# A change to a kernel

A Trainium2 kernel in Tile for eight cores. Each change is traced through the code before it is run; then its result is given, and at the end why.

## The inputs

From the reference program:

~~~python
kernel_name = 'mk_perceiver_d1_seqx_r2_02f293'
~~~

The reference program's inputs, by name, type and shape, before any split over the cores:

~~~text
x: bfloat16 [16, 64, 512]
ctx_768: bfloat16 [16, 512, 384]
L0_xattn_Wq: bfloat16 [512, 512]
L0_xattn_Wk: bfloat16 [384, 512]
L0_xattn_Wv: bfloat16 [384, 512]
L0_xattn_Wo: bfloat16 [512, 512]
L0_xattn_bo: bfloat16 [512]
L0_attn_Wq: bfloat16 [512, 512]
L0_attn_Wk: bfloat16 [512, 512]
L0_attn_Wv: bfloat16 [512, 512]
L0_attn_Wf: bfloat16 [16, 512]
L0_attn_Wg1: bfloat16 [32, 512]
L0_attn_Wg2: bfloat16 [512, 32]
L0_attn_ln_w: bfloat16 [512]
L0_attn_Wo: bfloat16 [512, 512]
L0_ffn_gate_w: bfloat16 [512, 8]
L0_ffn_w1: bfloat16 [8, 512, 2048]
L0_ffn_b1: bfloat16 [8, 2048]
L0_ffn_w2: bfloat16 [8, 2048, 512]
L0_ffn_b2: bfloat16 [8, 512]
~~~

## The kernel

This version passes the check below. Parts that the changes do not touch are left out, as marked.

~~~python
import numpy as np
import ml_dtypes
from concourse import bass, libnrt, mybir
from concourse import replica_groups as RG
from concourse.expressions import smin
BF = mybir.dt.bfloat16
F32 = mybir.dt.float32
I32 = mybir.dt.int32
U32 = mybir.dt.uint32
F16 = mybir.dt.float16
AF = mybir.ActivationFunctionType
OP = mybir.AluOpType
AX = mybir.AxisListType
ET = mybir.EngineType
CORES = ("core_a", "core_b", "hbm")
C0 = 320
PIECES = ((0, 2), (2, 4))
OB = 448
YW = OB + 1152
def input_shard_spec():
    return {
        "x": (CORES, None, None),
        "ctx_768": (CORES, None, None),
        "L0_ffn_w1": (CORES, None, None),
        "L0_ffn_w2": (CORES, None, None),
        "L0_ffn_b1": (CORES, None),
        "L0_attn_Wq": (CORES, None),
        "L0_attn_Wk": (CORES, None),
        "L0_attn_Wv": (CORES, None),
        "L0_attn_Wo": (CORES, None),
    }
def _consts():
    idx = np.arange(128)
    ustrict = (idx[:, None] < idx[None, :]).astype(np.float32)
    e64 = np.zeros((128, 64), np.float32)
    e64[idx, idx % 64] = 1.0
    e0 = e64.copy()
    e0[:, 0] = 0.0
    packed = np.concatenate([ustrict, np.ones((128, 128), np.float32), e64, e0], axis=1)
    return packed.astype(ml_dtypes.bfloat16)
def kernel(tc, ins, outs):
    nc = tc.nc
    V, S, G, PE, SY = nc.vector, nc.scalar, nc.gpsimd, nc.tensor, nc.sync
    out = outs[0].rearrange("b s d -> (b s) d")
    from contextlib import ExitStack
    ctx = ExitStack()
    with ctx:
        cp = ctx.enter_context(tc.sbuf_pool(name="persist", bufs=1))
        wk = ctx.enter_context(tc.sbuf_pool(name="work", bufs=2))
        order = ctx.enter_context(ExitStack())
# ... lines 51 to 54 left out
        iota_d = nc.inline_tensor(np.tile(np.arange(1, 1025, dtype=np.float16), (128, 1)), name="iotac")
        io8_d = nc.inline_tensor(np.tile(np.arange(8, dtype=np.uint32), (128, 1)), name="iota8")
        cst = cp.tile([128, pk.shape[1]], BF, name="cst")
        idt = cp.tile([128, 128], BF, name="idt")
        id_d = nc.inline_tensor(np.eye(128, dtype=np.float32).astype(ml_dtypes.bfloat16), name="identc")
        ident = idt[:, :]
        ustr = cst[:, 0:128]
        ones = cst[:, 128:256]
        e64 = cst[:, 256:320]
        e0 = cst[:, 320:384]
        iota = cp.tile([128, 1024], F16, name="iota")
        io8 = cp.tile([128, 8], U32, name="io8")
        NG = 1024 + 64
        gwall = ab.tile([128, 8, NG], BF, name="gwall")
        xall = cp.tile([128, 8, 512], BF, name="xall")
        mall = cp.tile([128, 8, 16], BF, name="mall")
        PW = [128 * (p[1] - p[0]) for p in PIECES]
        NP = len(PIECES)
        yall = [cp.tile([128, 8, w], BF, name=f"yall{i}") for i, w in enumerate(PW)]
        fall = [cp.tile([128, 8, w], BF, name=f"fall{i}") for i, w in enumerate(PW)]
        cc = ctx.enter_context(tc.collective(
            replica_groups=[list(range(8))], sems=3 + 2 * NP,
            shared_outs=[gwall[:], xall[:], mall[:]] + [t[:] for t in yall + fall]))
        ctxn = ab.tile([128, 8, 384], BF, name="ctxn")
        wkt = ab.tile([128, 3, 512], BF, name="wkt")
        wvt = ab.tile([128, 3, 512], BF, name="wvt")
        wqt = ab.tile([128, 4, 512], BF, name="wqt")
        wot = ab.tile([128, 4, 512], BF, name="wot")
        bot = ab.tile([1, 512], BF, name="bot")
        xb = cp.tile([128, 512], BF, name="xb")
        gwn = [ab.tile([128, 512], BF, name=f"gwn{i}") for i in range(2)]
        wfg = ab.tile([48, 512], BF, name="wfg")
        wg2 = ab.tile([128, 4, 32], BF, name="wg2")
        lnb = ab.tile([128, 512], BF, name="lnb")
        gatew = cp.tile([128, 4, 8], BF, name="gatew")
        gater = cp.tile([128, 8], BF, name="gater")
        b1n = cp.tile([16, 128], BF, name="b1n")
        b2n = cp.tile([8, 512], BF, name="b2n")
        w1 = cp.tile([128, 4, 2048], BF, name="w1")
        w2 = cp.tile([128, 16, 512], BF, name="w2")
        yT = cp.tile([128, 4, YW], BF, name="yT")
# ... lines 96 to 98 left out
        S.dma_start(out=ctxn[:, 0:4, :], in_=cin[0].rearrange("(p n) d -> p n d", n=4))
        SY.dma_start(out=wkt[:], in_=ins["L0_xattn_Wk"].rearrange("(k p) f -> p k f", p=128))
        S.dma_start(out=ctxn[:, 4:8, :], in_=cin[1].rearrange("(p n) d -> p n d", n=4))
# ... lines 102 to 111 left out
        pid = nc.sync.partition_id()
# ... lines 113 to 119 left out
        SY.dma_start(out=b2n[:], in_=ins["L0_ffn_b2"][:, :])
        SY.dma_start(out=iota[:], in_=iota_d[:, :])
        SY.dma_start(out=io8[:], in_=io8_d[:, :])
        nhalf = cp.tile([128, 16], F32, name="nhalf")
        zer = cp.tile([128, 128], BF, name="zer")
        V.memset(zer[:], 0.0)
        zmov = zer[:, 0:1].to_broadcast([128, 512])
        G.memset(nhalf[:], -0.5)
        G.memset(yT[:, :, C0:C0 + 128], 0.0)
        G.memset(yT[:, :, OB + 1024:YW], 0.0)
        def rsqrt(o, var, n=1):
            G.tensor_tensor(out=o, in0=var, in1=nhalf[:, 0:n], op=OP.pow)
        def stats(src, eps, nm):
            st = wk.tile([128, 6], F32, name="st" + nm)
            mv = wk.tile([128, 2], F32, name="mv" + nm)
            ve = wk.tile([128, 1], F32, name="ve" + nm)
            rs = wk.tile([128, 1], F32, name="rs" + nm)
            V.bn_stats(out=st[:], in_=src)
            V.bn_aggr(out=mv[:], in_=st[:])
            V.tensor_scalar(out=ve[:], in0=mv[:, 1:2], scalar1=eps, scalar2=None, op0=OP.add)
            rsqrt(rs[:], ve[:])
            return mv, rs
        def layernorm(src, dst, eps, nm):
            mv, rs = stats(src, eps, nm)
            V.tensor_scalar(out=dst, in0=src, scalar1=mv[:, 0:1], scalar2=rs[:], op0=OP.subtract, op1=OP.mult)
            return rs
        tog = [0]
        def evict(o, i):
            tog[0] ^= 1
            if tog[0]:
                V.tensor_copy(o, i)
            else:
                S.copy(o, i)
        def tp(dst_ps, src, k):
            PE.transpose(dst_ps, src, ident[0:k, 0:k])
        x2 = cp.tile([128, 512], F32, name="x2")
        x3 = cp.tile([128, 512], F32, name="x3")
        wfgT = ab.tile([128, 4, 48], BF, name="wfgT")
        wg2T = ab.tile([32, 512], BF, name="wg2T")
        b1T = cp.tile([128, 16], F32, name="b1T")
        gwmine = ab.tile([128, NG], BF, name="gwmine")
        gwc = cp.tile([128, 4, 8], F32, name="gwc")
        gch = cp.tile([128, 4, 8], BF, name="gch")
        gcl = cp.tile([128, 4, 8], BF, name="gcl")
        psctx = ExitStack()
        ps = psctx.enter_context(tc.psum_pool(name="psA", bufs=1))
        order.enter_context(tc.manual_schedule(engines={ET.PE, ET.DVE, ET.Activation, ET.Pool}))
        def ptile(shape, dt=F32, name="mm"):
            return ps.tile(shape, dt, name=name, tag="mm", bufs=6)
        def ttile(shape, name="pt", dt=BF):
            return ps.tile(shape, dt, name=name, tag="pt", bufs=2)
        def transpose4(src, ncol=4, c0=0):
            pt = ttile([128, ncol, 128])
            for k in range(ncol):
                tp(pt[:, k, :], src[:, c0 + 128 * k:c0 + 128 * k + 128], 128)
            return pt
        def warm(n):
            wrm = ptile([128, 512])
            for _ in range(n):
                PE.matmul(wrm[:], zer[:, :], zmov, start=True, stop=True)
        ctxT = ab.tile([128, 3, 1024], BF, name="ctxT")
        kT = ab.tile([128, 4, 2, 512], BF, name="kT")
        vv = ab.tile([128, 8, 512], BF, name="vv")
        xn = ab.tile([128, 512], BF, name="xn")
        xnT = ab.tile([128, 4, 128], BF, name="xnT")
        DC, AC = V.tensor_copy, S.copy
        def ctx_t(b, d, ev):
            pt = ttile([128, 4, 128])
            for n in range(4):
                tp(pt[:, n, :], ctxn[:, 4 * b + n, 128 * d:128 * d + 128], 128)
            ev(ctxT[:, d, 512 * b:512 * b + 512], pt[:].rearrange("p a b -> p (a b)"))
        def kmm(pk_, m, b, d):
            PE.matmul(pk_[:], wkt[:, d, 128 * m:128 * m + 128], ctxT[:, d, 512 * b:512 * b + 512], start=d == 0, stop=d == 2)
        def vproj(n, ev):
            pv = ptile([128, 512])
            for d in range(3):
                PE.matmul(pv[:], ctxT[:, d, 128 * n:128 * n + 128], wvt[:, d, :], start=d == 0, stop=d == 2)
            ev(vv[:, n, :], pv[:])
        warm(9)
        wof = ab.tile([128, 512], F32, name="wof")
        G.tensor_tensor(out=gwn[1][hi, :], in0=gwn[1][hi, :], in1=lnb[hi, :], op=OP.mult)
# ... lines 201 to 213 left out
        mv1, rs1 = stats(xb[:], 1e-5, "1")
        def k1(m, ev):
            pk_ = ptile([128, 512])
            for d in range(3):
                kmm(pk_, m, 1, d)
            ev(kT[:, m, 1, :], pk_[:])
        k1(0, AC)
        k1(1, DC)
        V.tensor_scalar(out=xn[:], in0=xb[:], scalar1=mv1[:, 0:1], scalar2=rs1[:], op0=OP.subtract, op1=OP.mult)
        k1(2, AC)
        pt = transpose4(xn)
        DC(xnT[:], pt[:])
        k1(3, AC)
        qT = ab.tile([128, 4, 128], BF, name="qT")
# ... lines 228 to 231 left out
        V.tensor_scalar(out=qT[:], in0=pq[:], scalar1=0.125, scalar2=None, op0=OP.mult)
        cm = ab.tile([128, 4], F32, name="cm")
        cmb = ab.tile([128, 4], BF, name="cmb")
        jk = ab.tile([128, 512], BF, name="jk")
# ... lines 236 to 240 left out
        rsum = ab.tile([128, 8], F32, name="rsum")
        rrec = ab.tile([128, 8], F32, name="rrec")
        attnT = ab.tile([128, 8, 4, 128], BF, name="attnT")
        ats = {}
        def score(g):
# ... lines 246 to 251 left out
            for u in range(2):
                h = 2 * g + u
                nm = wk.tile([128, 1], F32, name="nm", bufs=4)
                V.tensor_reduce(out=nm[:], in_=sps[u][:], axis=AX.X, op=OP.max, negate=True)
                at = wk.tile([128, 512], BF, name="at", bufs=4)
                S.activation(out=at[:], in_=sps[u][:], func=AF.Exp, bias=nm[:], scale=1.0, accum_out=rsum[:, h:h + 1])
                ats[h] = at
        def attn_t(h, ev):
            pt = transpose4(ats[h])
            ev(attnT[:, h, :, :], pt[:])
# ... lines 262 to 265 left out
        gmean = cp.tile([128, 8], F32, name="gmean")
        grc = cp.tile([128, 8], F32, name="grc")
        grh = cp.tile([128, 2, 8], BF, name="grh")
        V.tensor_scalar(out=gmean[:], in0=pgm[:], scalar1=1.0 / 512, scalar2=None, op0=OP.mult)
        G.tensor_tensor(out=grc[hi, :], in0=gater[hi, :], in1=gmean[hi, :], op=OP.subtract)
        G.tensor_copy(grh[hi, 0, :], grc[hi, :])
        G.tensor_tensor(out=grh[hi, 1, :], in0=grc[hi, :], in1=grh[hi, 0, :], op=OP.subtract)
# ... lines 273 to 280 left out
        for k in range(4):
            for j in range(2):
                PE.matmul(pwg[:, k, :], gwn[1][hi, 128 * k:128 * k + 128], grh[hi, j, :], start=j == 0, stop=False)
                PE.matmul(pwg[:, k, :], cmb[hi, 1:2].to_broadcast([64, 128]), grh[hi, j, :], start=False, stop=j == 1)
        AC(gwmine[:, 1024:1056], pwg[:].rearrange("p a b -> p (a b)"))
        V.tensor_tensor(out=gwmine[:, 1056:1088], in0=pwg[:].rearrange("p a b -> p (a b)"), in1=gwmine[:, 1024:1056], op=OP.subtract)
        incg = cc.remote_dma_broadcast_einops(gwall[:], gwmine[:], remote_sem=cc.sems[0], repeat="R p f -> S p R f")
        V.tensor_copy(w1[0:1, 0, 0:1], gwmine[0:1, 1087:1088])
        V.tensor_copy(w2[0:1, 0, 0:1], gwmine[0:1, 1087:1088])
        SY.dma_start(out=w1[:], in_=ins["L0_ffn_w1"][0].rearrange("(k p) f -> p k f", p=128))
        SY.dma_start(out=w2[:], in_=ins["L0_ffn_w2"][0].rearrange("(k p) f -> p k f", p=128))
        dht = ab.tile([128, 16, 64], BF, name="dht")
        G.tensor_copy(dht[:], e64.unsqueeze(1).to_broadcast([128, 16, 64]))
        G.tensor_tensor(out=gwc[:], in0=gatew[:], in1=gmean[:].unsqueeze(1).to_broadcast([128, 4, 8]), op=OP.subtract)
        G.tensor_copy(gch[:], gwc[:])
        G.tensor_tensor(out=gcl[:], in0=gwc[:], in1=gch[:], op=OP.subtract)
        gv = gwall[:, :, 0:1024].rearrange("p r (a k m o) -> p r a k m o", a=2, k=4, m=2)
        gwg = gwall[:, :, 1024:1088].rearrange("p r (j c) -> p c r j", j=2)
        score(1)
        attn_t(0, DC)
        vproj(3, AC)
        attn_t(1, DC)
# ... lines 303 to 309 left out
        pt = ttile([128, 4, 48], dt=F32)
# ... lines 311 to 318 left out
        po = ptile([128, 8, 64])
        def av(h):
            for n in range(4):
                for b in range(2):
                    PE.matmul(po[64 * b:64 * b + 64, h, :], attnT[:, h, n, 64 * b:64 * b + 64], vv[:, 4 * b + n, 64 * h:64 * h + 64], start=n == 0, stop=n == 3)
        px = ptile([128, 512])
        pxt = ptile([128, 4, 128])
        on = ab.tile([128, 512], BF, name="on")
        oT = ab.tile([128, 4, 128], BF, name="oT")
        def on_half(u):
            c = slice(256 * u, 256 * u + 256)
            V.tensor_tensor(out=on[:, c].rearrange("p (h d) -> p h d", d=64), in0=po[:, 4 * u:4 * u + 4, :], in1=rrec[:, 4 * u:4 * u + 4].unsqueeze(2).to_broadcast([128, 4, 64]), op=OP.mult)
        def ot_half(u):
            pt = transpose4(on, 2, 256 * u)
            DC(oT[:, 2 * u:2 * u + 2, :], pt[:])
        def wo_half(u):
            for k in (2 * u, 2 * u + 1):
                PE.matmul(px[:], oT[:, k, :], wot[:, k, :], start=False, stop=k == 3)
            for m in range(4):
                c = slice(128 * m, 128 * m + 128)
                for k in (2 * u, 2 * u + 1):
                    PE.matmul(pxt[:, m, :], wot[:, k, c], oT[:, k, :], start=False, stop=m == 3 and k == 3)
# ... lines 341 to 363 left out
        junk = wk.tile([1, 1], F32, name="junk")
        S.activation(out=junk[:], in_=rsum[0:1, 7:8], func=AF.Silu)
# ... lines 366 to 368 left out
        x2T = ab.tile([128, 2, 4, 128], BF, name="x2T")
        AC(x2T[:, 0], pxt[:])
        st2 = wk.tile([128, 6], F32, name="st2")
        mv2 = wk.tile([128, 2], F32, name="mv2")
        ve2 = wk.tile([128, 1], F32, name="ve2")
        rs2 = wk.tile([128, 1], F32, name="rs2")
        V.bn_stats(out=st2[:], in_=px[:])
        V.bn_aggr(out=mv2[:], in_=st2[:])
        V.tensor_scalar(out=ve2[:], in0=mv2[:, 1:2], scalar1=1e-5, scalar2=None, op0=OP.add)
        rsqrt(rs2[:], ve2[:])
        V.tensor_tensor(out=x2T[:, 1], in0=pxt[:], in1=x2T[:, 0], op=OP.subtract)
        AC(x2[:], px[:])
        cc.wait_inc(cc.sems[0], incg, acquire=[gwall[:]])
        xT = x2T[:, 0]
        rh2 = ab.tile([128, 1], F32, name="rh2")
        V.tensor_scalar(out=rh2[:], in0=rs2[:], scalar1=0.5, scalar2=None, op0=OP.mult)
        pz = ttile([128, 16], dt=F32)
        for k in range(4):
            PE.matmul(pz[:], xT[:, k, :], wfgT[:, k, 0:16], start=k == 0, stop=k == 3)
        def proj(a, i):
            pp = ptile([128, 8, 64])
            for k in range(4):
                PE.matmul(pp[:], xT[:, k, :], gv[:, :, a, k, i, :], start=k == 0, stop=k == 3)
            return pp[:].rearrange("p r o -> p (r o)")
        pk_, pq_ = proj(0, 1), proj(0, 0)
        sg = ab.tile([128, 16], F32, name="sg")
        sh = ab.tile([128, 16], BF, name="sh")
        sl = ab.tile([128, 16], BF, name="sl")
        kn = ab.tile([128, 512], BF, name="kn")
        qn = ab.tile([128, 512], BF, name="qn")
        S.activation(out=sg[:], in_=pz[:], func=AF.Tanh, scale=rh2[:])
        S.activation(out=kn[:], in_=pk_, func=AF.Silu, scale=rs2[:])
        V.tensor_scalar(out=sg[:], in0=sg[:], scalar1=0.5, scalar2=0.5, op0=OP.mult, op1=OP.add)
        DC(sh[:], sg[:])
        V.tensor_tensor(out=sl[:], in0=sg[:], in1=sh[:], op=OP.subtract)
        S.activation(out=qn[:], in_=pq_, func=AF.Silu, scale=rs2[:])
        pds = [ptile([128, 8, 64]) for _ in range(2)]
        def decay_mm(u):
            for h in range(8 * u, 8 * u + 8):
                for j, s_ in enumerate((sh, sl)):
                    for b in range(2):
                        r = slice(64 * b, 64 * b + 64)
                        PE.matmul(pds[u][r, h % 8, :], s_[r, h:h + 1].to_broadcast([64, 64]), e0[r, :], start=j == 0, stop=j == 1)
        decay_mm(0)
        decay_mm(1)
        kgT = ab.tile([128, 4, 128], BF, name="kgT")
        qgT = ab.tile([128, 4, 128], BF, name="qgT")
        k2 = ab.tile([128, 512], BF, name="k2")
        rk = ab.tile([128, 16], F32, name="rk")
        V.tensor_tensor(out=k2[:], in0=kn[:], in1=kn[:], op=OP.mult)
        V.tensor_reduce(out=rk[:], in_=k2[:].rearrange("p (h d) -> p h d", d=32), axis=AX.X, op=OP.add)
        V.tensor_scalar(out=rk[:], in0=rk[:], scalar1=1e-24, scalar2=None, op0=OP.max)
        rsqrt(rk[:, 0:8], rk[:, 0:8], 8)
        rsqrt(rk[:, 8:16], rk[:, 8:16], 8)
        pt = transpose4(kn)
        AC(kgT[:], pt[:])
        pt = transpose4(qn)
        AC(qgT[:], pt[:])
        dT = ab.tile([128, 16, 64], BF, name="dT")
        def scan(u):
            V.tensor_tensor_scan(out=dT[:, 8 * u:8 * u + 8, :].rearrange("p h t -> p (h t)"), data0=pds[u][:].rearrange("p h t -> p (h t)"),
                                 data1=dht[:, 8 * u:8 * u + 8, :].rearrange("p h t -> p (h t)"), initial=0.0, op0=OP.mult, op1=OP.add)
# ... lines 431 to 433 left out
        an = ab.tile([128, 16, 64], BF, name="an")
# ... lines 435 to 441 left out
        vg = ab.tile([128, 512], BF, name="vg")
        S.activation(out=vg[:], in_=pv_, func=AF.Silu, scale=rs2[:])
# ... lines 444 to 446 left out
        g1T = ab.tile([32, 128], BF, name="g1T")
# ... lines 448 to 450 left out
        tg = ab.tile([128, 512], BF, name="tg")
        S.activation(out=tg[:], in_=pgg[:], func=AF.Tanh, scale=rh2[:])
# ... lines 453 to 457 left out
        lx = cp.tile([128, 8], F32, name="lx")
        AC(lx[:], pxl[:])
        wgs = ab.tile([128, 32], F32, name="wgs")
        wgh = ab.tile([128, 2, 32], BF, name="wgh")
        V.tensor_reduce(out=wgs[:], in_=gwg, axis=AX.XY, op=OP.add)
# ... lines 463 to 465 left out
        am = ab.tile([128, 16, 64], BF, name="am")
        vs = ab.tile([128, 16, 32], BF, name="vs")
        og = ab.tile([128, 512], BF, name="og")
# ... lines 469 to 479 left out
        V.tensor_tensor(out=wgh[:, 1, :], in0=wgs[:], in1=wgh[:, 0, :], op=OP.subtract)
        V.scalar_tensor_tensor(out=og[:], in0=tg[:], scalar=1.0, in1=pb[:].rearrange("p h d -> p (h d)"), op0=OP.add, op1=OP.mult)
        ogT = ab.tile([128, 4, 128], BF, name="ogT")
        pt = transpose4(og)
        AC(ogT[:], pt[:])
        S.activation(out=junk[:], in_=ogT[0:1, 0, 0:1], func=AF.Gelu)
# ... lines 486 to 490 left out
        py = ptile([128, 8, 64])
        for k in range(4):
            PE.matmul(py[:], ogT[:, k, :], gv[:, :, 1, k, 1, :], start=k == 0, stop=k == 3)
        lg = cp.tile([128, 8], F32, name="lg")
        m8 = cp.tile([128, 8], F32, name="m8")
        i8 = cp.tile([128, 8], U32, name="i8")
        M12 = cp.tile([128, 2, 8], F32, name="M12")
        msend = cp.tile([128, 8, 16], BF, name="msend")
        V.scalar_tensor_tensor(out=lg[:], in0=pl[:], scalar=rs3[:], in1=lx[:], op0=OP.mult, op1=OP.add)
        V.max(out=m8[:], in_=lg[:])
        V.max_index(out=i8[:], in_max=m8[:], in_values=lg[:])
        V.scalar_tensor_tensor(out=x3[:], in0=py[:].rearrange("p r o -> p (r o)"), scalar=rs3[:], in1=x2[:], op0=OP.mult, op1=OP.add)
        mv4, rs4 = stats(x3[:], 1e-5, "4")
        V.tensor_tensor(out=M12[:], in0=io8[:].unsqueeze(1).to_broadcast([128, 2, 8]), in1=i8[:, 0:2].unsqueeze(2).to_broadcast([128, 2, 8]), op=OP.is_equal)
        V.tensor_tensor(out=msend[:], in0=M12[:, 0].unsqueeze(2).to_broadcast([128, 8, 16]), in1=M12[:, 1].unsqueeze(2).to_broadcast([128, 8, 16]), op=OP.add)
        inc1 = cc.remote_dma_broadcast_einops(mall[:], msend[:], remote_sem=cc.sems[1], rearrange="R p S f -> S p R f")
        mine = cp.tile([128, 512], BF, name="mine")
        V.tensor_scalar(out=mine[:], in0=x3[:], scalar1=mv4[:, 0:1], scalar2=rs4[:], op0=OP.subtract, op1=OP.mult)
        inc0 = cc.remote_dma_broadcast_einops(xall[:], mine[:], remote_sem=cc.sems[2], repeat="R p f -> S p R f")
        warm(6)
        cc.wait_inc(cc.sems[1], inc1, acquire=[mall[:]])
        mr = mall[:, :, 0]
        mi = cp.tile([128, 8], BF, name="mi")
        V.tensor_tensor_scan(out=mi[:], data0=ones[:, 0:8], data1=mr, initial=0.0, op0=OP.mult, op1=OP.add)
        plr = ptile([128, 8])
        PE.matmul(plr[:], ustr, mr, start=True, stop=True)
        pof = ptile([128, 8])
        PE.matmul(pof[:], ones, mi[:], start=True, stop=True)
        ofb = cp.tile([1, 1], F32, name="ofb")
        ofi = cp.tile([1, 9], I32, name="ofi")
        wni = cp.tile([1, 7], I32, name="wni")
        V.tensor_scalar(out=wni[:], in0=pof[0:1, 0:7], scalar1=float(C0), scalar2=None, op0=OP.min)
        slr = cp.tile([128, 8], F32, name="slr")
        V.scalar_tensor_tensor(out=slr[:], in0=plr[:], scalar=1.0, in1=mr, op0=OP.add, op1=OP.mult)
        P = cp.tile([128, 8, 128], BF, name="P")
        for r in range(8):
            V.tensor_scalar(out=P[:, r, :], in0=iota[:, 0:128], scalar1=slr[:, r:r + 1], scalar2=None, op0=OP.is_equal)
        V.tensor_scalar(out=ofb[:], in0=pof[0:1, 7:8], scalar1=C0 + 0.5, scalar2=float(OB), op0=OP.is_gt, op1=OP.mult)
        V.tensor_scalar(out=ofi[:, 0:8], in0=pof[0:1, :], scalar1=ofb[:], scalar2=None, op0=OP.add)
        V.tensor_copy(ofi[:, 8:9], ofb[:])
        psctx.close()
        abctx.close()
        fp = ctx.enter_context(tc.sbuf_pool(name="ffnp", bufs=1))
        ps = ctx.enter_context(tc.psum_pool(name="psC", bufs=1))
        def htile(shape, dt=F32, name="ph"):
            return ps.tile(shape, dt, name=name, tag="ph", bufs=4)
        def ytile(shape, name="py"):
            return ps.tile(shape, F32, name=name, tag="py", bufs=3)
        why = "counts of a 0/1 mask over 1024 tokens, plus a fixed base"
        pgx = [htile([128, 512]) for d in range(4)]
        for d in range(4):
            PE.matmul(pgx[d][:], zer[:, :], zmov, start=True, stop=False)
        _, win = nc.values_load_multi_w_load_instructions(wni[0:1, 0:7], engines=[ET.PE], min_val=0, max_val=C0, skip_runtime_bounds_check_because=why, bass_reorder=False)
        cc.wait_inc(cc.sems[2], inc0, acquire=[xall[:]])
        for r in range(8):
            for d in range(4):
                dst = pgx[d][:, 0:128] if r == 0 else pgx[d][:, bass.ds(win[r - 1], 128)]
                PE.matmul(dst, xall[:, r, 128 * d:128 * d + 128], P[:, r, :], start=False, stop=r == 7)
        cnt = nc.values_load(ofi[0:1, 7:8], min_val=0, max_val=OB + 1024, skip_runtime_bounds_check_because=why)
        with tc.If(cnt > C0):
            mw = fp.tile([128, 8], BF, name="mw")
            sw = fp.tile([128, 8], F32, name="sw")
            Pw = fp.tile([128, 8, 512], BF, name="Pw")
            xw = fp.tile([128, 4, 512], BF, name="xw")
            hw = fp.tile([128, 16, 512], BF, name="hw")
            pg_ = ytile([128, 8])
            V.tensor_tensor(out=mw[:], in0=mi[:], in1=mr, op=OP.subtract)
            PE.matmul(pg_[:], ustr, mr, start=True, stop=False)
            PE.matmul(pg_[:], ones, mw[:], start=False, stop=True)
            V.scalar_tensor_tensor(out=sw[:], in0=pg_[:], scalar=1.0, in1=mr, op0=OP.add, op1=OP.mult)
            with tc.For_i(0, 1024, 512) as c0:
                for r in range(8):
                    V.tensor_scalar(out=Pw[:, r, :], in0=iota[:, 0:512], scalar1=sw[:, r:r + 1], scalar2=None, op0=OP.is_equal)
                V.tensor_scalar(out=sw[:], in0=sw[:], scalar1=-512.0, scalar2=None, op0=OP.add)
                for d in range(4):
                    px_ = ytile([128, 512])
                    for r in range(8):
                        PE.matmul(px_[:], xall[:, r, 128 * d:128 * d + 128], Pw[:, r, :], start=r == 0, stop=r == 7)
                    V.tensor_copy(xw[:, d, :], px_[:])
                for f in range(16):
                    ph = ytile([128, 512])
                    for d in range(4):
                        PE.matmul(ph[:], w1[:, d, 128 * f:128 * f + 128], xw[:, d, :], start=d == 0, stop=d == 3)
                    S.activation(out=hw[:, f, :], in_=ph[:], func=AF.Gelu, bias=b1T[:, f:f + 1], scale=1.0)
                for d in range(4):
                    py_ = ytile([128, 512])
                    for f in range(16):
                        PE.matmul(py_[:], w2[:, f, 128 * d:128 * d + 128], hw[:, f, :], start=f == 0, stop=f == 15)
                    V.tensor_copy(yT[:, d, bass.ds(c0 + OB, 512)], py_[:])
        xg = fp.tile([128, 4, C0], BF, name="xg")
        hT = fp.tile([128, 16, C0], BF, name="hT")
        ysend = [fp.tile([128, 8, w], BF, name=f"ysend{i}") for i, w in enumerate(PW)]
        pwT = fp.tile([128, 8, 128], BF, name="pwT")
        wT = fp.tile([8, 128], BF, name="wT")
        for d in range(4):
            evict(xg[:, d, :], pgx[d][:, 0:C0])
        order.close()
        for f in range(16):
            ph = htile([128, C0])
            for d in range(4):
                PE.matmul(ph[:], w1[:, d, 128 * f:128 * f + 128], xg[:, d, :], start=d == 0, stop=d == 3)
            S.activation(out=hT[:, f, :], in_=ph[:], func=AF.Gelu, bias=b1T[:, f:f + 1], scale=1.0)
        offs = [nc.values_load(ofi[0:1, r:r + 1], engines=[ET.PE], min_val=0, max_val=OB + 1024, skip_runtime_bounds_check_because=why) for r in (8, 0, 1, 2, 3, 4, 5, 6)]
        dlt = cp.tile([128, 1], F32, name="dlt")
        V.scalar_tensor_tensor(out=dlt[:], in0=m8[:, 0:1], scalar=m8[:, 1:2], in1=rs4[:], op0=OP.subtract, op1=OP.mult)
        S.activation(out=dlt[:], in_=dlt[:], func=AF.Tanh, scale=0.5)
        wa = cp.tile([128, 2], F32, name="wa")
        V.tensor_scalar(out=wa[:, 0:1], in0=dlt[:], scalar1=0.5, scalar2=0.5, op0=OP.mult, op1=OP.add)
        V.tensor_scalar(out=wa[:, 1:2], in0=dlt[:], scalar1=-0.5, scalar2=0.5, op0=OP.mult, op1=OP.add)
        W = cp.tile([128, 8], F32, name="W")
        V.tensor_scalar(out=M12[:, 0], in0=M12[:, 0], scalar1=wa[:, 0:1], scalar2=None, op0=OP.mult)
        V.scalar_tensor_tensor(out=W[:], in0=M12[:, 1], scalar=wa[:, 1:2], in1=M12[:, 0], op0=OP.mult, op1=OP.add)
        Wb = cp.tile([128, 8], BF, name="Wb")
        V.tensor_copy(Wb[:], W[:])
        plc = ps.tile([128, 8], F32, name="plc", tag="sm", bufs=1)
        PE.matmul(plc[:], ustr, msend[:, :, 0], start=True, stop=True)
        sll = cp.tile([128, 8], F32, name="sll")
        V.scalar_tensor_tensor(out=sll[:], in0=plc[:], scalar=1.0, in1=msend[:, :, 0], op0=OP.add, op1=OP.mult)
        pw = fp.tile([128, 8, 128], BF, name="pw")
        for e in range(8):
            V.tensor_scalar(out=pw[:, e, :], in0=iota[:, 0:128], scalar1=sll[:, e:e + 1], scalar2=W[:, e:e + 1], op0=OP.is_equal, op1=OP.mult)
        ptw = ps.tile([128, 8, 128], BF, name="ptw", tag="sm", bufs=1)
        for e in range(8):
            tp(ptw[:, e, :], pw[:, e, :], 128)
        V.tensor_copy(pwT[:], ptw[:])
        ptw2 = ps.tile([8, 128], BF, name="ptw2", tag="sm", bufs=1)
        tp(ptw2[:], Wb[:], 128)
        V.tensor_copy(wT[:], ptw2[:])
        for i in range(NP):
            G.memset(fall[i][:, 1:8, :], 0.0)
        def out_mm(i, fs, pys):
            for f in fs:
                for d in range(*PIECES[i]):
                    PE.matmul(pys[d - PIECES[i][0]][:], w2[:, f, 128 * d:128 * d + 128], hT[:, f, :], start=f == 0, stop=f == 15)
        def send_back(i):
            lo, up = PIECES[i]
            n = up - lo
            q = 4 // n
            for r0 in range(0, 8, q):
                pt = htile([128, q, PW[i]], BF)
                for r in range(r0, r0 + q):
                    for d in range(lo, up):
                        PE.transpose(pt[:, r - r0, 128 * (d - lo):128 * (d - lo) + 128], yT[:, d, bass.ds(offs[r], 128)], ident)
                (S.copy if (r0 // q) % 4 == 1 else V.tensor_copy)(ysend[i][:, r0:r0 + q, :], pt[:])
            return cc.remote_dma_broadcast_einops(yall[i][:], ysend[i][:], remote_sem=cc.sems[3 + i], rearrange="R p S f -> S p R f")
        def finish(i, inc):
            lo, up = PIECES[i]
            cc.wait_inc(cc.sems[3 + i], inc, acquire=[yall[i][:]])
            pf = ytile([128, PW[i]], name="pf")
            PE.matmul(pf[:], wT[:], b2n[:, 128 * lo:128 * up], start=True, stop=False)
            for e in range(8):
                PE.matmul(pf[:], pwT[:, e, :], yall[i][:, e, :], start=False, stop=e == 7)
            V.tensor_tensor(out=fall[i][:, 0, :], in0=pf[:], in1=x3[:, 128 * lo:128 * up], op=OP.add)
        inca = []
        for i in range(NP):
            pys = [ytile([128, C0]) for d in range(*PIECES[i])]
            out_mm(i, range(8), pys)
            if i:
                inca.append(send_back(i - 1))
            out_mm(i, range(8, 16), pys)
            for d in range(*PIECES[i]):
                evict(yT[:, d, 0:C0], pys[d - PIECES[i][0]][:])
        inca.append(send_back(NP - 1))
        for i in range(NP):
            if i:
                wrm = ytile([128, 512], name="pf")
                for _ in range(6):
                    PE.matmul(wrm[:], zer[:, :], zmov, start=True, stop=True)
            finish(i, inca[i])
        for arm in tc.SwitchCoreId([ET.Pool], n=128):
            rk_ = arm.logical % 8
            base = arm.logical - rk_
            dst = int(RG.logical_to_physical_core_id(base))
            pa_ = libnrt.PhysicalAddress.from_phys(dst)
            if rk_:
                for i in range(NP):
                    cc.remote_dma(fall[i][:, rk_, :], fall[i][:, 0, :], remote_sem=cc.sems[3 + NP + i], pid=pa_.pnc, routing_id=pa_.rid,
                                  dma_engine_mask=RG.get_dma_mask_from_physical(arm.pa.phys, dst))
            else:
                tot = sum(bin(RG.get_dma_mask_from_physical(int(RG.logical_to_physical_core_id(base + r)), dst)).count("1") for r in range(1, 8))
                for i in range(NP):
                    cc.wait_inc(cc.sems[3 + NP + i], tot, acquire=[fall[i][:]])
        for i, (lo, up) in enumerate(PIECES):
            SY.dma_start(out=out[:, 128 * lo:128 * up].rearrange("(r p) f -> p r f", p=128), in_=fall[i][:])
~~~

## The check

Each version is built for the chip and then run in the instruction-level simulator with its race detector on. The run must end, and the outputs must be finite and agree with the reference within bounds. A version can fail by a data race, a semaphore race, a deadlock, NaN or inf, wrong values, a read of memory that it has not written, or a refusal by the build. The simulator fills memory that was never written with NaN and refuses most reads of bytes that still belong to an earlier tile. Tile gives a tile its slot at its first write; tiles of one tag take their slots in the order in which the code first writes them, while other ready work may be reordered; a deadlock over slots is found when the kernel is built.

## Change 1, to the kernel above

~~~diff
--- before.py
+++ after.py
@@ -14,9 +14,9 @@
 ET = mybir.EngineType
 CORES = ("core_a", "core_b", "hbm")
 C0 = 320
-PIECES = ((0, 2), (2, 4))
-OB = 448
-YW = OB + 1152
+PIECES = ((0, 2), (2, 3), (3, 4))
+WMAX = 384
+YW = 1216
 def input_shard_spec():
     return {
         "x": (CORES, None, None),
@@ -66,15 +66,15 @@
         io8 = cp.tile([128, 8], U32, name="io8")
         NG = 1024 + 64
         gwall = ab.tile([128, 8, NG], BF, name="gwall")
-        xall = cp.tile([128, 8, 512], BF, name="xall")
+        xall = [cp.tile([128, 8, 256], BF, name=f"xall{i}") for i in range(2)]
         mall = cp.tile([128, 8, 16], BF, name="mall")
         PW = [128 * (p[1] - p[0]) for p in PIECES]
         NP = len(PIECES)
         yall = [cp.tile([128, 8, w], BF, name=f"yall{i}") for i, w in enumerate(PW)]
         fall = [cp.tile([128, 8, w], BF, name=f"fall{i}") for i, w in enumerate(PW)]
         cc = ctx.enter_context(tc.collective(
-            replica_groups=[list(range(8))], sems=3 + 2 * NP,
-            shared_outs=[gwall[:], xall[:], mall[:]] + [t[:] for t in yall + fall]))
+            replica_groups=[list(range(8))], sems=4 + 2 * NP,
+            shared_outs=[gwall[:], mall[:]] + [t[:] for t in xall + yall + fall]))
         ctxn = ab.tile([128, 8, 384], BF, name="ctxn")
         wkt = ab.tile([128, 3, 512], BF, name="wkt")
         wvt = ab.tile([128, 3, 512], BF, name="wvt")
@@ -125,8 +125,7 @@
         V.memset(zer[:], 0.0)
         zmov = zer[:, 0:1].to_broadcast([128, 512])
         G.memset(nhalf[:], -0.5)
-        G.memset(yT[:, :, C0:C0 + 128], 0.0)
-        G.memset(yT[:, :, OB + 1024:YW], 0.0)
+        G.memset(yT[:, :, C0:YW], 0.0)
         def rsqrt(o, var, n=1):
             G.tensor_tensor(out=o, in0=var, in1=nhalf[:, 0:n], op=OP.pow)
         def stats(src, eps, nm):
@@ -162,7 +161,7 @@
         gch = cp.tile([128, 4, 8], BF, name="gch")
         gcl = cp.tile([128, 4, 8], BF, name="gcl")
         psctx = ExitStack()
-        ps = psctx.enter_context(tc.psum_pool(name="psA", bufs=1))
+        ps = ctx.enter_context(tc.psum_pool(name="psA", bufs=1))
         order.enter_context(tc.manual_schedule(engines={ET.PE, ET.DVE, ET.Activation, ET.Pool}))
         def ptile(shape, dt=F32, name="mm"):
             return ps.tile(shape, dt, name=name, tag="mm", bufs=6)
@@ -505,8 +504,11 @@
         V.tensor_tensor(out=msend[:], in0=M12[:, 0].unsqueeze(2).to_broadcast([128, 8, 16]), in1=M12[:, 1].unsqueeze(2).to_broadcast([128, 8, 16]), op=OP.add)
         inc1 = cc.remote_dma_broadcast_einops(mall[:], msend[:], remote_sem=cc.sems[1], rearrange="R p S f -> S p R f")
         mine = cp.tile([128, 512], BF, name="mine")
-        V.tensor_scalar(out=mine[:], in0=x3[:], scalar1=mv4[:, 0:1], scalar2=rs4[:], op0=OP.subtract, op1=OP.mult)
-        inc0 = cc.remote_dma_broadcast_einops(xall[:], mine[:], remote_sem=cc.sems[2], repeat="R p f -> S p R f")
+        incx = []
+        for i in range(2):
+            c = slice(256 * i, 256 * i + 256)
+            V.tensor_scalar(out=mine[:, c], in0=x3[:, c], scalar1=mv4[:, 0:1], scalar2=rs4[:], op0=OP.subtract, op1=OP.mult)
+            incx.append(cc.remote_dma_broadcast_einops(xall[i][:], mine[:, c], remote_sem=cc.sems[2 + i], repeat="R p f -> S p R f"))
         warm(6)
         cc.wait_inc(cc.sems[1], inc1, acquire=[mall[:]])
         mr = mall[:, :, 0]
@@ -516,159 +518,167 @@
         PE.matmul(plr[:], ustr, mr, start=True, stop=True)
         pof = ptile([128, 8])
         PE.matmul(pof[:], ones, mi[:], start=True, stop=True)
-        ofb = cp.tile([1, 1], F32, name="ofb")
-        ofi = cp.tile([1, 9], I32, name="ofi")
+        ofi = cp.tile([1, 8], I32, name="ofi")
         wni = cp.tile([1, 7], I32, name="wni")
-        V.tensor_scalar(out=wni[:], in0=pof[0:1, 0:7], scalar1=float(C0), scalar2=None, op0=OP.min)
+        V.tensor_scalar(out=wni[:], in0=pof[0:1, 0:7], scalar1=float(WMAX), scalar2=None, op0=OP.min)
+        V.tensor_copy(ofi[:], pof[0:1, :])
         slr = cp.tile([128, 8], F32, name="slr")
         V.scalar_tensor_tensor(out=slr[:], in0=plr[:], scalar=1.0, in1=mr, op0=OP.add, op1=OP.mult)
         P = cp.tile([128, 8, 128], BF, name="P")
         for r in range(8):
             V.tensor_scalar(out=P[:, r, :], in0=iota[:, 0:128], scalar1=slr[:, r:r + 1], scalar2=None, op0=OP.is_equal)
-        V.tensor_scalar(out=ofb[:], in0=pof[0:1, 7:8], scalar1=C0 + 0.5, scalar2=float(OB), op0=OP.is_gt, op1=OP.mult)
-        V.tensor_scalar(out=ofi[:, 0:8], in0=pof[0:1, :], scalar1=ofb[:], scalar2=None, op0=OP.add)
-        V.tensor_copy(ofi[:, 8:9], ofb[:])
-        psctx.close()
         abctx.close()
         fp = ctx.enter_context(tc.sbuf_pool(name="ffnp", bufs=1))
-        ps = ctx.enter_context(tc.psum_pool(name="psC", bufs=1))
-        def htile(shape, dt=F32, name="ph"):
-            return ps.tile(shape, dt, name=name, tag="ph", bufs=4)
-        def ytile(shape, name="py"):
-            return ps.tile(shape, F32, name=name, tag="py", bufs=3)
-        why = "counts of a 0/1 mask over 1024 tokens, plus a fixed base"
-        pgx = [htile([128, 512]) for d in range(4)]
+        why = "counts of a 0/1 mask over 1024 tokens"
+        pgx = [ptile([128, 512]) for d in range(4)]
         for d in range(4):
             PE.matmul(pgx[d][:], zer[:, :], zmov, start=True, stop=False)
-        _, win = nc.values_load_multi_w_load_instructions(wni[0:1, 0:7], engines=[ET.PE], min_val=0, max_val=C0, skip_runtime_bounds_check_because=why, bass_reorder=False)
-        cc.wait_inc(cc.sems[2], inc0, acquire=[xall[:]])
-        for r in range(8):
-            for d in range(4):
-                dst = pgx[d][:, 0:128] if r == 0 else pgx[d][:, bass.ds(win[r - 1], 128)]
-                PE.matmul(dst, xall[:, r, 128 * d:128 * d + 128], P[:, r, :], start=False, stop=r == 7)
-        cnt = nc.values_load(ofi[0:1, 7:8], min_val=0, max_val=OB + 1024, skip_runtime_bounds_check_because=why)
+        _, win = nc.values_load_multi_w_load_instructions(wni[0:1, 0:7], engines=[ET.PE], min_val=0, max_val=WMAX, skip_runtime_bounds_check_because=why, bass_reorder=False)
+        cnt = nc.values_load(ofi[0:1, 7:8], min_val=0, max_val=1024, skip_runtime_bounds_check_because=why)
+        for i in range(2):
+            cc.wait_inc(cc.sems[2 + i], incx[i], acquire=[xall[i][:]])
         with tc.If(cnt > C0):
             mw = fp.tile([128, 8], BF, name="mw")
             sw = fp.tile([128, 8], F32, name="sw")
-            Pw = fp.tile([128, 8, 512], BF, name="Pw")
-            xw = fp.tile([128, 4, 512], BF, name="xw")
-            hw = fp.tile([128, 16, 512], BF, name="hw")
-            pg_ = ytile([128, 8])
+            Pw = fp.tile([128, 8, 128], BF, name="Pw")
+            xw = fp.tile([128, 4, 128], BF, name="xw")
+            hw = fp.tile([128, 16, 128], BF, name="hw")
+            pg_ = ttile([128, 8], dt=F32)
             V.tensor_tensor(out=mw[:], in0=mi[:], in1=mr, op=OP.subtract)
             PE.matmul(pg_[:], ustr, mr, start=True, stop=False)
             PE.matmul(pg_[:], ones, mw[:], start=False, stop=True)
             V.scalar_tensor_tensor(out=sw[:], in0=pg_[:], scalar=1.0, in1=mr, op0=OP.add, op1=OP.mult)
-            with tc.For_i(0, 1024, 512) as c0:
+            V.tensor_scalar(out=sw[:], in0=sw[:], scalar1=-float(C0), scalar2=None, op0=OP.add)
+            with tc.For_i(C0, cnt, 128) as c0:
                 for r in range(8):
-                    V.tensor_scalar(out=Pw[:, r, :], in0=iota[:, 0:512], scalar1=sw[:, r:r + 1], scalar2=None, op0=OP.is_equal)
-                V.tensor_scalar(out=sw[:], in0=sw[:], scalar1=-512.0, scalar2=None, op0=OP.add)
+                    V.tensor_scalar(out=Pw[:, r, :], in0=iota[:, 0:128], scalar1=sw[:, r:r + 1], scalar2=None, op0=OP.is_equal)
+                V.tensor_scalar(out=sw[:], in0=sw[:], scalar1=-128.0, scalar2=None, op0=OP.add)
+                px_ = ttile([128, 4, 128], dt=F32)
                 for d in range(4):
-                    px_ = ytile([128, 512])
                     for r in range(8):
-                        PE.matmul(px_[:], xall[:, r, 128 * d:128 * d + 128], Pw[:, r, :], start=r == 0, stop=r == 7)
-                    V.tensor_copy(xw[:, d, :], px_[:])
+                        PE.matmul(px_[:, d, :], xall[d // 2][:, r, 128 * (d % 2):128 * (d % 2) + 128], Pw[:, r, :], start=r == 0, stop=r == 7)
+                V.tensor_copy(xw[:], px_[:])
                 for f in range(16):
-                    ph = ytile([128, 512])
+                    ph = ttile([128, 128], dt=F32)
                     for d in range(4):
                         PE.matmul(ph[:], w1[:, d, 128 * f:128 * f + 128], xw[:, d, :], start=d == 0, stop=d == 3)
                     S.activation(out=hw[:, f, :], in_=ph[:], func=AF.Gelu, bias=b1T[:, f:f + 1], scale=1.0)
+                py_ = ttile([128, 4, 128], dt=F32)
                 for d in range(4):
-                    py_ = ytile([128, 512])
                     for f in range(16):
-                        PE.matmul(py_[:], w2[:, f, 128 * d:128 * d + 128], hw[:, f, :], start=f == 0, stop=f == 15)
-                    V.tensor_copy(yT[:, d, bass.ds(c0 + OB, 512)], py_[:])
+                        PE.matmul(py_[:, d, :], w2[:, f, 128 * d:128 * d + 128], hw[:, f, :], start=f == 0, stop=f == 15)
+                V.tensor_copy(yT[:, :, bass.ds(c0, 128)], py_[:])
         xg = fp.tile([128, 4, C0], BF, name="xg")
         hT = fp.tile([128, 16, C0], BF, name="hT")
         ysend = [fp.tile([128, 8, w], BF, name=f"ysend{i}") for i, w in enumerate(PW)]
         pwT = fp.tile([128, 8, 128], BF, name="pwT")
         wT = fp.tile([8, 128], BF, name="wT")
-        for d in range(4):
-            evict(xg[:, d, :], pgx[d][:, 0:C0])
-        order.close()
-        for f in range(16):
-            ph = htile([128, C0])
+        dlt = cp.tile([128, 1], F32, name="dlt")
+        wa = cp.tile([128, 2], F32, name="wa")
+        W = cp.tile([128, 8], F32, name="W")
+        Wb = cp.tile([128, 8], BF, name="Wb")
+        sll = cp.tile([128, 8], F32, name="sll")
+        pw = fp.tile([128, 8, 128], BF, name="pw")
+        for i in range(2):
+            for r in range(8):
+                for j in range(2):
+                    d = 2 * i + j
+                    dst = pgx[d][:, 0:128] if r == 0 else pgx[d][:, bass.ds(win[r - 1], 128)]
+                    PE.matmul(dst, xall[i][:, r, 128 * j:128 * j + 128], P[:, r, :], start=False, stop=r == 7)
+            for j in range(2):
+                (DC, AC)[j](xg[:, 2 * i + j, :], pgx[2 * i + j][:, 0:C0])
+        def w1mm(f):
+            ph = ptile([128, C0])
             for d in range(4):
                 PE.matmul(ph[:], w1[:, d, 128 * f:128 * f + 128], xg[:, d, :], start=d == 0, stop=d == 3)
             S.activation(out=hT[:, f, :], in_=ph[:], func=AF.Gelu, bias=b1T[:, f:f + 1], scale=1.0)
-        offs = [nc.values_load(ofi[0:1, r:r + 1], engines=[ET.PE], min_val=0, max_val=OB + 1024, skip_runtime_bounds_check_because=why) for r in (8, 0, 1, 2, 3, 4, 5, 6)]
-        dlt = cp.tile([128, 1], F32, name="dlt")
+        for f in range(4):
+            w1mm(f)
+        for i in range(NP):
+            G.memset(fall[i][:, 1:8, :], 0.0)
         V.scalar_tensor_tensor(out=dlt[:], in0=m8[:, 0:1], scalar=m8[:, 1:2], in1=rs4[:], op0=OP.subtract, op1=OP.mult)
         S.activation(out=dlt[:], in_=dlt[:], func=AF.Tanh, scale=0.5)
-        wa = cp.tile([128, 2], F32, name="wa")
         V.tensor_scalar(out=wa[:, 0:1], in0=dlt[:], scalar1=0.5, scalar2=0.5, op0=OP.mult, op1=OP.add)
         V.tensor_scalar(out=wa[:, 1:2], in0=dlt[:], scalar1=-0.5, scalar2=0.5, op0=OP.mult, op1=OP.add)
-        W = cp.tile([128, 8], F32, name="W")
         V.tensor_scalar(out=M12[:, 0], in0=M12[:, 0], scalar1=wa[:, 0:1], scalar2=None, op0=OP.mult)
         V.scalar_tensor_tensor(out=W[:], in0=M12[:, 1], scalar=wa[:, 1:2], in1=M12[:, 0], op0=OP.mult, op1=OP.add)
-        Wb = cp.tile([128, 8], BF, name="Wb")
         V.tensor_copy(Wb[:], W[:])
-        plc = ps.tile([128, 8], F32, name="plc", tag="sm", bufs=1)
+        plc = ttile([128, 8], dt=F32)
         PE.matmul(plc[:], ustr, msend[:, :, 0], start=True, stop=True)
-        sll = cp.tile([128, 8], F32, name="sll")
         V.scalar_tensor_tensor(out=sll[:], in0=plc[:], scalar=1.0, in1=msend[:, :, 0], op0=OP.add, op1=OP.mult)
-        pw = fp.tile([128, 8, 128], BF, name="pw")
         for e in range(8):
             V.tensor_scalar(out=pw[:, e, :], in0=iota[:, 0:128], scalar1=sll[:, e:e + 1], scalar2=W[:, e:e + 1], op0=OP.is_equal, op1=OP.mult)
-        ptw = ps.tile([128, 8, 128], BF, name="ptw", tag="sm", bufs=1)
+        for f in range(4, 12):
+            w1mm(f)
+        ptw = ttile([128, 8, 128])
         for e in range(8):
             tp(ptw[:, e, :], pw[:, e, :], 128)
-        V.tensor_copy(pwT[:], ptw[:])
-        ptw2 = ps.tile([8, 128], BF, name="ptw2", tag="sm", bufs=1)
+        DC(pwT[:], ptw[:])
+        ptw2 = ttile([8, 128])
         tp(ptw2[:], Wb[:], 128)
-        V.tensor_copy(wT[:], ptw2[:])
-        for i in range(NP):
-            G.memset(fall[i][:, 1:8, :], 0.0)
+        DC(wT[:], ptw2[:])
+        _, offs = nc.values_load_multi_w_load_instructions(ofi[0:1, 0:7], engines=[ET.PE], min_val=0, max_val=1024, skip_runtime_bounds_check_because=why, bass_reorder=False)
+        for f in range(12, 16):
+            w1mm(f)
         def out_mm(i, fs, pys):
             for f in fs:
                 for d in range(*PIECES[i]):
                     PE.matmul(pys[d - PIECES[i][0]][:], w2[:, f, 128 * d:128 * d + 128], hT[:, f, :], start=f == 0, stop=f == 15)
+        def y_evict(i, pys):
+            lo, up = PIECES[i]
+            if up - lo == 1:
+                DC(yT[:, lo, 0:C0 // 2], pys[0][:, 0:C0 // 2])
+                AC(yT[:, lo, C0 // 2:C0], pys[0][:, C0 // 2:])
+            else:
+                for d in range(lo, up):
+                    (DC, AC)[d % 2](yT[:, d, 0:C0], pys[d - lo][:])
         def send_back(i):
             lo, up = PIECES[i]
-            n = up - lo
-            q = 4 // n
+            q = 4 // (up - lo)
             for r0 in range(0, 8, q):
-                pt = htile([128, q, PW[i]], BF)
+                pt = ttile([128, q, PW[i]])
                 for r in range(r0, r0 + q):
                     for d in range(lo, up):
-                        PE.transpose(pt[:, r - r0, 128 * (d - lo):128 * (d - lo) + 128], yT[:, d, bass.ds(offs[r], 128)], ident)
-                (S.copy if (r0 // q) % 4 == 1 else V.tensor_copy)(ysend[i][:, r0:r0 + q, :], pt[:])
-            return cc.remote_dma_broadcast_einops(yall[i][:], ysend[i][:], remote_sem=cc.sems[3 + i], rearrange="R p S f -> S p R f")
+                        src = yT[:, d, 0:128] if r == 0 else yT[:, d, bass.ds(offs[r - 1], 128)]
+                        PE.transpose(pt[:, r - r0, 128 * (d - lo):128 * (d - lo) + 128], src, ident)
+                (DC, AC)[(r0 // q) % 2](ysend[i][:, r0:r0 + q, :], pt[:])
+            return cc.remote_dma_broadcast_einops(yall[i][:], ysend[i][:], remote_sem=cc.sems[4 + i], rearrange="R p S f -> S p R f")
         def finish(i, inc):
             lo, up = PIECES[i]
-            cc.wait_inc(cc.sems[3 + i], inc, acquire=[yall[i][:]])
-            pf = ytile([128, PW[i]], name="pf")
+            cc.wait_inc(cc.sems[4 + i], inc, acquire=[yall[i][:]])
+            pf = ptile([128, PW[i]])
             PE.matmul(pf[:], wT[:], b2n[:, 128 * lo:128 * up], start=True, stop=False)
             for e in range(8):
                 PE.matmul(pf[:], pwT[:, e, :], yall[i][:, e, :], start=False, stop=e == 7)
             V.tensor_tensor(out=fall[i][:, 0, :], in0=pf[:], in1=x3[:, 128 * lo:128 * up], op=OP.add)
-        inca = []
-        for i in range(NP):
-            pys = [ytile([128, C0]) for d in range(*PIECES[i])]
-            out_mm(i, range(8), pys)
-            if i:
-                inca.append(send_back(i - 1))
-            out_mm(i, range(8, 16), pys)
-            for d in range(*PIECES[i]):
-                evict(yT[:, d, 0:C0], pys[d - PIECES[i][0]][:])
-        inca.append(send_back(NP - 1))
-        for i in range(NP):
-            if i:
-                wrm = ytile([128, 512], name="pf")
-                for _ in range(6):
-                    PE.matmul(wrm[:], zer[:, :], zmov, start=True, stop=True)
-            finish(i, inca[i])
-        for arm in tc.SwitchCoreId([ET.Pool], n=128):
-            rk_ = arm.logical % 8
-            base = arm.logical - rk_
-            dst = int(RG.logical_to_physical_core_id(base))
-            pa_ = libnrt.PhysicalAddress.from_phys(dst)
-            if rk_:
-                for i in range(NP):
-                    cc.remote_dma(fall[i][:, rk_, :], fall[i][:, 0, :], remote_sem=cc.sems[3 + NP + i], pid=pa_.pnc, routing_id=pa_.rid,
+            for arm in tc.SwitchCoreId([ET.Pool], n=128):
+                rk_ = arm.logical % 8
+                base = arm.logical - rk_
+                dst = int(RG.logical_to_physical_core_id(base))
+                pa_ = libnrt.PhysicalAddress.from_phys(dst)
+                if rk_:
+                    cc.remote_dma(fall[i][:, rk_, :], fall[i][:, 0, :], remote_sem=cc.sems[4 + NP + i], pid=pa_.pnc, routing_id=pa_.rid,
                                   dma_engine_mask=RG.get_dma_mask_from_physical(arm.pa.phys, dst))
-            else:
-                tot = sum(bin(RG.get_dma_mask_from_physical(int(RG.logical_to_physical_core_id(base + r)), dst)).count("1") for r in range(1, 8))
-                for i in range(NP):
-                    cc.wait_inc(cc.sems[3 + NP + i], tot, acquire=[fall[i][:]])
-        for i, (lo, up) in enumerate(PIECES):
+                else:
+                    tot = sum(bin(RG.get_dma_mask_from_physical(int(RG.logical_to_physical_core_id(base + r)), dst)).count("1") for r in range(1, 8))
+                    cc.wait_inc(cc.sems[4 + NP + i], tot, acquire=[fall[i][:]])
             SY.dma_start(out=out[:, 128 * lo:128 * up].rearrange("(r p) f -> p r f", p=128), in_=fall[i][:])
+        py0 = [ptile([128, C0]) for _ in range(2)]
+        out_mm(0, range(16), py0)
+        y_evict(0, py0)
+        py1 = [ptile([128, C0])]
+        out_mm(1, range(4), py1)
+        inc0 = send_back(0)
+        out_mm(1, range(4, 16), py1)
+        y_evict(1, py1)
+        py2 = [ptile([128, C0])]
+        out_mm(2, range(4), py2)
+        inc1 = send_back(1)
+        out_mm(2, range(4, 8), py2)
+        finish(0, inc0)
+        out_mm(2, range(8, 16), py2)
+        y_evict(2, py2)
+        inc2 = send_back(2)
+        finish(1, inc1)
+        finish(2, inc2)
+        order.close()
~~~

### Trace

1. The diff, hunk by hunk.
 - `PIECES` goes from two to three, `OB` goes, `WMAX = 384`, and `YW` goes from 1600 to 1216.
 - `xall` splits into two [128, 8, 256] tiles; `sems` becomes 4 + 2·3 = 10.
 - One memset covers `yT[:, :, C0:YW]`.
 - `psA` stays open to the end; `psC` and its tags ph, py and sm go.
 - `mine` is normalised and broadcast in two halves on sems 2 and 3.
 - `ofi` becomes [1, 8], without a base; `wni` is clamped at 384.
 - The `tc.If` moves ahead of the gather and runs `For_i(C0, cnt, 128)` on 128-column tiles of tag pt.
 - The gather goes by halves, the weight setup sits among `w1mm` calls, `offs` has seven entries, `finish` contains the `SwitchCoreId`, the tail is interleaved, and `order.close()` comes last.

2. Semaphore indices. `gwall` uses 0, `mall` 1, `xall` 2 and 3, `yall` `4 + i` = 4, 5, 6, and `fall` `4 + NP + i` = 7, 8, 9. Ten are requested, each with one stream and one wait. The name `inc1` is rebound by `inc1 = send_back(1)`, but its earlier use, `cc.wait_inc(cc.sems[1], inc1, ...)`, lies far above. No two streams share a count.

3. Does any PSUM tile exceed a bank or the eight banks? Tag mm has 6 and pt has 2, so 8 in all. `px_` and `py_` are 4·128·4 = 2048 bytes, one bank. `ptw` is 8·128·2 = 2048. `send_back(0)` has q = 2, PW = 256: 1024 bytes; `send_back(1)` has q = 4, PW = 128: 1024. `pf` is at most 256 fp32. All fit.

4. Can slots deadlock now that one pool serves everything? `pgx` takes four of six mm slots while `plr` and `pof` may hold the other two; those two are read by `wni`, `ofi` and `slr`, which need no later PE work. `w1mm(0)` and `w1mm(1)` then get two slots, and `pgx` frees after the xg copies, written ahead of `w1mm`. In the tail `py0` (2), `py1`, `py2` and one `pf` are at most 5 alive. For pt, the order is `pg_`, `px_`, sixteen `ph`, `py_`, `plc`, `ptw`, `ptw2`, and then the send tiles; each reader is one DVE or ACT op placed directly afterwards or shortly after. `plc` is read by `sll`, which waits on nothing later than itself. No cycle appears.

5. Does `start=r == 0` on four column blocks of `px_` destroy earlier sums? The Trainium skill says that a first matmul clears the status bits, not the data, of the bank. Block d is finished (r = 7) before block d+1 starts, so nothing accumulates later onto a cleared block. `py_` runs f from 0 to 15 inside each d, likewise. The open groups in `pgx` live in other banks, so the `If` between their zero matmul and the gather leaves their bits alone.

6. Window arithmetic. Rank r starts at `win[r-1]` = min(prefix, 384), and 384 + 128 = 512 is the end of the bank. A prefix of 384 or less is placed exactly; a larger one lands at 384..511. Only `pgx[d][:, 0:C0]`, columns 0..319, is read, so a clamped window never pollutes it.

7. The overflow loop. `sw` is the 1-based global slot minus 320; unselected tokens give -320 and only fall, so they never equal iota 1..128. The first trip, c0 = 320, takes slots 321..448, which are positions 320..447. The second, c0 = 448, has `sw` lowered by 128. With cnt = 1024 the last trip is c0 = 960, ending at 1088, below 1216. With cnt = 330 there is one trip. `xall[d // 2][:, r, 128 * (d % 2):...]` selects d = 3 as tile 1, columns 128..255. That is right. `cnt` is loaded without an engine list, as the older branch needed for its `If`, and its declared maximum of 1024 bounds c0 + 128 by 1152, still inside `yT`.

8. Are any unread or unwritten bytes met in `send_back`? `src` runs to offs + 128, at most 1152. Columns 0..319 come from `y_evict`, and 320..1215 from the memset or the loop. Columns past the count hold gelu of the bias through w2, finite, and `pwT` is zero for them. The old `offs[0]` was the base, now 0; `offs[r - 1]` uses `ofi[0:7]`, the inclusive prefixes. That is consistent.

9. `y_evict` for a one-block piece has DVE read columns 0..159 and ACT 160..319 of one bank. The skill states that two engines on the same bank and quadrant collide, reads included. Is this unordered? Both reads are of one tile, and Tile serialises same-bank accesses from two engines within a tensor, so they are ordered by semaphores. The collision is closed.

10. `mine` halves: the first broadcast reads columns 0..255 while DVE writes 256..511, disjoint bytes. Both `xall` waits precede the `If` that reads both tiles and the gather.

11. Is there a cross-core cycle now that Pool keeps order to the end? Rank 0's Pool stops in `finish(0)` until seven cores deliver `fall[0]`. Each needs `yall[0]` from all cores, including rank 0's `send_back(0)`, which is written before `finish(0)`. Rank 0's `send_back(1)` is earlier too. `send_back(2)` follows the stop, but no core's `finish(0)` needs it. `finish(1)` waits for `send_back(1)`, `finish(2)` for `send_back(2)`, both issued by then. On PE, `pf` of `finish(0)` waits only for `yall[0]`. The waits descend and no cycle forms.

12. Could a peer's `fall` write meet rank 0's own memset of `fall[i][:, 1:8, :]`? That memset is now written before `w1mm(4)`, with Pool held in program order, and any peer write needs rank 0's later `send_back(i)`. How the broadcast is tied to the memset's completion is builder behaviour not shown; the distance is larger than in the passing version. `acquire=[fall[i][:]]` orders the final DMA on rank 0.

13. Removed names: `htile`, `ytile`, `ofb`, `OB` have no remaining printed use. `psctx` is left empty. `abctx.close()` with the PSUM pool open concerns another memory space. `fp` shrinks: `hw` falls from 16 KiB to 4 KiB per partition.

14. Weighing. Every traced suspicion closed. The riskiest new accesses are `bass.ds(c0, 128)` under a run-time loop end, closed by `max_val=1024` and `YW = 1216`, and the Pool stop inside `finish`, closed by `send_back(0)` and `send_back(1)` preceding `finish(0)`. The forecast is a pass, with residual doubt about control flow inside the manual schedule.

Verdict before the run: it passes the check (chance of passing: 75 in 100).

### Result

The version failed with a data race.

~~~text
concourse.bass_interp.WorkerRaceCondition: Worker process crashed during simulation: 1 (exit code 1)
Worker 1 raised bass_rust.RaceCondition: Multi-core race on fall0_114: prior op issued by core 0, current op issued by core 1 (detected on core 0)
WRITE(fall0_114) without proper synchronization with prior op WRITE(fall0_114) which is core 0 Pool instruction #25, but this WRITE is only synchronized with core 0 Pool instructions through #24.
Prior Instruction I-1343 :  PL Memset out=[dt.bfloat16@fall0_114_set+256:[[2048, 128], [1, 1792]]] mode=Const constant=0  update:S[Pool_88]++1 layer=timed_kernel
Current Instruction I-1584 :  PL RemoteDMAHostgenTriggerAnt wait:S[monotonic_255]>=R[Pool_monotonic_255_cnt] out=[dt.bfloat16@fall0_114_set+256:[[2048, 128], [1, 256]]] in=[dt.bfloat16@fall0_114_set:[[2048, 128], [1, 256]]] local_sem_update=SyncUpdate(sync_type='semaphore', id=126, ant_name='DMAHOSTGEN3_88', update_mode='sem-add-imm', update_value=16, update_reg=None) dma_engine_masks=[65535] alu_ops=[0] n_srcs=[1] n_dsts=[1] dst_core_ids=[4] dst_routing_ids=[0] dst_write_sems=[108] dst_write_sem_names=['collective_7_88'] src_core_ids=[256] src_read_sems=[256] src_read_sem_names=['']  layer=ti [cut]
Prior Instruction Traceback:
File "kernel.py", line 598, in kernel
G.memset(fall[i][:, 1:8, :], 0.0)
Current Instruction Traceback:
File "kernel.py", line 678, in kernel
finish(0, inc0)
File "kernel.py", line 660, in finish
cc.remote_dma(fall[i][:, rk_, :], fall[i][:, 0, :], remote_sem=cc.sems[4 + NP + i], pid=pa_.pnc, routing_id=pa_.rid,
~~~

## Trying a fix

Core 1's RemoteDMA from `finish(0, inc0)` writes slot 1 of core 0's `fall0_114`, the bytes from +256. Core 0's Pool memset #25 writes all 1792 elements from +256. The write is ordered behind core 0's Pool only through #24, likely the `rsqrt` of `stats(x3[:], 1e-5, "4")`, whose result reaches every peer through `mine`. Nothing that `send_back(0)` sends reads the memset, so its place earlier in the text, on which step 12 relied, is not completion. The change put the memset after `w1mm(3)` and moved `order.close()` behind it, so Pool can no longer bring it forward, as it likely did before. A repair must finish all three memsets before a Pool result that core 0 sends on. Placed behind `gcl`, inside the manual order, they precede that `rsqrt`; `fall[1]` and `fall[2]` have the same slip.

~~~diff
--- before.py
+++ after.py
@@ -294,4 +294,6 @@
         G.tensor_copy(gch[:], gwc[:])
         G.tensor_tensor(out=gcl[:], in0=gwc[:], in1=gch[:], op=OP.subtract)
+        for i in range(NP):
+            G.memset(fall[i][:, 1:8, :], 0.0)
         gv = gwall[:, :, 0:1024].rearrange("p r (a k m o) -> p r a k m o", a=2, k=4, m=2)
         gwg = gwall[:, :, 1024:1088].rearrange("p r (j c) -> p c r j", j=2)
@@ -595,6 +597,4 @@
         for f in range(4):
             w1mm(f)
-        for i in range(NP):
-            G.memset(fall[i][:, 1:8, :], 0.0)
         V.scalar_tensor_tensor(out=dlt[:], in0=m8[:, 0:1], scalar=m8[:, 1:2], in1=rs4[:], op0=OP.subtract, op1=OP.mult)
         S.activation(out=dlt[:], in_=dlt[:], func=AF.Tanh, scale=0.5)
~~~

The three memsets now have lower Pool numbers than the last `rsqrt`. DVE waits for that one before it writes `mine`, and every peer receives `mine` before it can write `fall`. The `fall` tiles have their own persistent slots, so an earlier memset takes no other tile's place and adds no space. What remains is a second fault in the late control flow or in the tail, which this race stopped the run from reaching. Chance of passing: 80 in 100.

The patched version passed the check.

The run confirms that the race is gone with the memsets behind `gcl`; it was not run on a chip. This cures the fault by a real order and gives up only the late place beside `w1mm`; the memsets now precede the Pool work for `rs2`. The run reported `fall0` alone, so the need for the other two rests on the code. "A repair must finish all three memsets before a Pool result that core 0 sends on" is too strict: a wait on each memset that the send of the matching `send_back(i)` is ordered behind would do. The +256 in the message counts elements of `fall0`, whose row is 2048 elements, so "the bytes from +256" should read the elements from +256. The numbering of #24 and "as it likely did before" are guesses.

## Why change 1 failed

The rule comes from the message: program order on Pool is not completion; some wait or an explicit drain on the way to the send that releases the peers must cover the memset. What protected these lines before the change is not shown; likely it was the free placement after `order.close()`.

On a chip only the checker objects, as far as the printed lines show: the memset is issued before twelve `w1mm` calls, all of `out_mm(0)` and a remote round trip; not run there.

The trace in hindsight. Step 12 quoted the right pair and then closed it wrongly. It took "Pool held in program order" and a larger distance as an order, and called the tie to completion unseen builder behaviour. The printed code let it be asked: after the `rsqrt` for `rs4`, no printed line before `send_back(0)` consumes a later Pool result.

Steps 11 and 14 are also false in saying that Pool stops in `finish(0)`. `cc.wait_inc` by default executes nothing; it holds this core's later accesses to the acquired buffers. The absence of a cycle still stands. By the same rule, the wait on rank 0 does not order the peer's push after the memset.

Step 8 overstates one point without harm: columns of `yT` from 320 on that no trip of the loop writes hold the memset's zeros, not gelu of the bias through `w2`.

To carry over. When a local clear of a buffer that peers write is moved, or engines come under manual order, find a wait on the clear's completion, or an explicit drain behind the clear, on the path to the message that releases the peers; a later place on the same Pool queue is neither.
